# A change to a kernel

A Trainium2 kernel in raw Bass for eight cores. Each change is traced through the code before it is run; then its result is given, and at the end why.

## The inputs

From the reference program:

~~~python
kernel_name = 'mk_dlrm_tower_d1_rec_r8_9814b5'
~~~

The reference program's inputs, by name, type and shape, before any split over the cores:

~~~text
dense_ctx: float32 [2048, 16]
ids: int32 [2048, 40]
tbl_0: float32 [12500, 32]
tbl_1: float32 [1250, 32]
tbl_2: float32 [1000, 32]
tbl_3: float32 [12500, 32]
tbl_4: float32 [125000, 32]
tbl_5: float32 [125000, 32]
tbl_6: float32 [1000, 32]
tbl_7: float32 [125000, 32]
tbl_8: float32 [1250, 32]
tbl_9: float32 [1000, 32]
tbl_10: float32 [12500, 32]
tbl_11: float32 [1250, 32]
tbl_12: float32 [125000, 32]
tbl_13: float32 [12500, 32]
tbl_14: float32 [1250, 32]
tbl_15: float32 [1000, 32]
tbl_16: float32 [12500, 32]
tbl_17: float32 [12500, 32]
tbl_18: float32 [125000, 32]
tbl_19: float32 [12500, 32]
tbl_20: float32 [125000, 32]
tbl_21: float32 [1000, 32]
tbl_22: float32 [1000, 32]
tbl_23: float32 [1000, 32]
tbl_24: float32 [12500, 32]
tbl_25: float32 [12500, 32]
tbl_26: float32 [12500, 32]
tbl_27: float32 [1250, 32]
tbl_28: float32 [1000, 32]
tbl_29: float32 [1000, 32]
tbl_30: float32 [1000, 32]
tbl_31: float32 [12500, 32]
tbl_32: float32 [1000, 32]
tbl_33: float32 [1250, 32]
tbl_34: float32 [12500, 32]
tbl_35: float32 [1000, 32]
tbl_36: float32 [1000, 32]
tbl_37: float32 [1250, 32]
tbl_38: float32 [1000, 32]
tbl_39: float32 [12500, 32]
W_top1: float32 [796, 512]
b_top1: float32 [512]
W_top2: float32 [512, 256]
b_top2: float32 [256]
W_top3: float32 [256, 1]
L0_rec_W: float32 [780, 32, 32]
~~~

## The kernel

This version passes the check below. Lines that stand in the diff are not repeated here, as marked.

~~~python
from contextlib import ExitStack
import numpy as np
import concourse.bass as bass
from concourse import mybir
from concourse.alu_op_type import AluOpType as ALU
F32 = mybir.dt.float32
I32 = mybir.dt.int32
ACT = mybir.ActivationFunctionType
CORES = 8
P = 128
FIELDS = 40
DIM = 32
PER = P // DIM
GROUPS = FIELDS // PER
BATCH = 2048
ROWS = BATCH // CORES
BT = ROWS // P
DENSE = 16
H1, H2 = 512, 256
M1, M2 = H1 // P, H2 // P
KIND = "HHGHGHGGGG"
HOT_AT = [n for n in range(GROUPS) if KIND[n] == "H"]
COLD_AT = [n for n in range(GROUPS) if KIND[n] == "G"]
HOT_GROUPS = len(HOT_AT)
SMALL = (2, 6, 9, 15, 21, 22, 23, 28, 29, 30, 32, 35, 36, 38, 1, 8, 11, 14, 27, 33)[:PER * HOT_GROUPS]
SMALL_ROWS = (1000,) * 14 + (1250,) * 6
HOT = len(SMALL)
GROUP_ROWS = [max(SMALL_ROWS[PER * g:PER * (g + 1)]) for g in range(HOT_GROUPS)]
LOW_BITS = [3 if rows <= 8 * P else 4 for rows in GROUP_ROWS]
LOW = [1 << bits for bits in LOW_BITS]
HIGH = [-(-rows // low) for rows, low in zip(GROUP_ROWS, LOW)]
PARTS = [low * DIM // P for low in LOW]
TABLE_COLS = [PER * low * DIM for low in LOW]
TABLE_AT = [sum(TABLE_COLS[:g]) for g in range(HOT_GROUPS + 1)]
COLD = tuple(f for f in range(FIELDS) if f not in SMALL)
ORDER = [0] * FIELDS
for _i, _n in enumerate(HOT_AT):
    ORDER[PER * _n:PER * (_n + 1)] = SMALL[PER * _i:PER * (_i + 1)]
for _i, _n in enumerate(COLD_AT):
    ORDER[PER * _n:PER * (_n + 1)] = COLD[PER * _i:PER * (_i + 1)]
DIAGONAL = (((0, (1, 2)), (2, (3,)), (3, (0,))), ((1, (2, 3)),))
TILES = 4
def all_units():
    halves = [(n, h) for n in range(GROUPS) for h in range(n)]
    at = [[] for _ in range(GROUPS)]
    waiting = []
    for n in range(GROUPS):
        waiting += [(m, h) for m, h in halves if m == n]
        while len(waiting) > 1:
            two = sorted((waiting.pop(0), waiting.pop(0)), key=lambda x: x[1])
            at[n] += [("quad", two, 0), ("quad", two, 1)]
        if n % 2:
            at[n].append(("diagonal", n - 1))
    for half in waiting:
        at[GROUPS - 1].append(("half", half))
    return at
UNITS_AT = all_units()
UNIT_LIST = [u for us in UNITS_AT for u in us]
UNITS = len(UNIT_LIST)
# ... lines 60 to 66 stand in the diff
    if u >= LAST:
        return ZBLOCKS - 1, DIM * j + PER * (u - LAST)
    r = u % TWO_BLOCKS
    return 2 * (u // TWO_BLOCKS) + j % 2, DIM * (2 * (r % 2) + j // 2) + PER * (r // 2)
FIRST_COL = []
_cols = 0
for _u in UNIT_LIST:
    if _u[0] == "quad":
        FIRST_COL.append(_cols if _u[2] == 0 else FIRST_COL[-1])
        _cols += 2 * P if _u[2] == 1 else 0
    else:
# ... lines 78 to 84 stand in the diff
    unit, out = UNIT_LIST[u], []
    for j in range(TILES):
        i, k = divmod(j, 2)
        if unit[0] == "quad":
            n, h = unit[1][k]
            q = 2 * unit[2] + i
            out.append((FIRST_COL[u] + P * k, [(q, PER * n + q, h, range(PER))]))
        elif unit[0] == "half":
            n, h = unit[1]
            out.append((FIRST_COL[u] + P * j, [(j, PER * n + j, h, range(PER))]))
        else:
            n = unit[1] + i
            out.append((FIRST_COL[u] + P * j, [(q, PER * n + q, n, places) for q, places in DIAGONAL[k]]))
    return out
def last_group(u):
    unit = UNIT_LIST[u]
    if unit[0] == "quad":
        return max(n for n, _ in unit[1])
    return unit[1][0] if unit[0] == "half" else unit[1] + 1
PIECE_ENDS = []
for _p in range(PIECES):
    _want = W_COLS * (_p + 1) // PIECES
    PIECE_ENDS.append(min((end_col(u) for u in range(UNITS) if end_col(u) >= _want), default=W_COLS))
# ... lines 108 to 116 stand in the diff
    products = []
    waiting = []
    layer1 = []
    def slot(*what):
        slots.append(what)
        if what[0] in ("hot", "unit"):
            products.append(what)
        return len(slots) - 1
    def drain_two():
        u = waiting.pop(0)
        waiting.pop(0)
        order.append(("drain_units", u))
        if (u + 2) % TWO_BLOCKS == 0 or u + 2 == UNITS:
            blocks = sorted({z_place(u, j)[0] for j in range(TILES)})
            order.append(("zout", blocks))
            layer1.extend([("rest",)] + [("layer1", k, m) for k in blocks for m in range(M1) if m not in LATE])
    def piece_of_layer1():
        if layer1:
            order.append(layer1.pop(0))
    unit = 0
    for n in range(GROUPS):
        if KIND[n] == "H":
            g = HOT_AT.index(n)
            while len(waiting) > 1:
                drain_two()
            order += [("fill_hot", slot("hot", g, 0)), ("fill_hot", slot("hot", g, 1))]
            s = slot("turn", n)
            for part in range(PARTS[g]):
                order.append(("drain_hot", s, g, part))
                if part + 2 < PARTS[g]:
                    order.append(("fill_hot", slot("hot", g, part + 2)))
            order.append(("out", s, n))
# ... lines 149 to 154 stand in the diff
            continue
        ready = [u for m in range(n + 1) for u in range(UNITS) if u >= unit and UNIT_LIST[u] in UNITS_AT[m]]
        while ready:
            if UNIT_LIST[ready[0]][0] == "quad":
                two = [ready.pop(0), ready.pop(0)]
                order.append(("fill_two", [slot("unit", u) for u in two], two))
            else:
                two = [ready.pop(0)]
                order.append(("fill_one", slot("unit", two[0]), two[0]))
            unit += len(two)
            while len(waiting) > 1:
                drain_two()
            piece_of_layer1()
            piece_of_layer1()
# ... lines 169 to 178 stand in the diff
ORDERED, SLOTS, PRODUCTS = steps()
PRODUCT_OF = {what: i for i, what in enumerate(PRODUCTS)}
PRODUCT_SLOT = [SLOTS.index(what) for what in PRODUCTS]
DRAINS = [x for x in ORDERED if x[0] in ("drain_hot", "drain_units")]
DRAIN_OF = {}
for _i, _x in enumerate(DRAINS):
    if _x[0] == "drain_hot":
        DRAIN_OF[PRODUCT_OF["hot", _x[2], _x[3]]] = _i
    else:
        DRAIN_OF[PRODUCT_OF["unit", _x[1]]] = DRAIN_OF[PRODUCT_OF["unit", _x[1] + 1]] = _i
DRAIN_OF_UNITS = {x[1]: i for i, x in enumerate(DRAINS) if x[0] == "drain_units"}
DRAIN_NUMBER = {x[1:]: i for i, x in enumerate(DRAINS)}
# ... lines 191 to 198 stand in the diff
        def ps(name, shape):
            return ctx.enter_context(nc.psum_tensor(name, shape, F32))
# ... lines 201 to 208 stand in the diff
        table = sb("table", [P, TABLE_AT[-1]])
        gathered = sb("gathered", [P, len(COLD_AT), BT, P])
        emb = sb("emb", [P, GROUPS, ROWS])
# ... lines 212 to 219 stand in the diff
        h2 = sb("h2", [P, M2, ROWS])
        y = sb("y_sb", [1, ROWS])
        blank = sb("blank", [P, ROWS])
        blank2 = sb("blank2", [P, 1])
        ident = consts_sb[:, IDENT:IDENT + P]
        sel = consts_sb[:, SEL:SEL + SELS * DIM].rearrange("p (r m) -> p r m", r=SELS)
        fold = consts_sb[:, FOLD:FOLD + DIM]
        row_number = consts_sb[:, ROW:ROW + 1]
        low_number = consts_sb[:, LOWS:LOWS + max(PARTS)]
        b1_sb = consts_sb[:, B1:B1 + M1]
        b2_sb = consts_sb[:, B2:B2 + M2]
        w3_sb = consts_sb[:, W3:W3 + M2]
        t_ps = ps("t_ps", [P, T_RING, TILES, ROWS])
        h1_ps = ps("h1_ps", [P, M1 - len(LATE), ROWS])
        z_ps = ps("z_ps", [P, 2, ROWS])
        idx_loaded = sem("idx_loaded")
        hot_loaded = [sem(f"hot_loaded{g}") for g in range(HOT_GROUPS)]
        consts_loaded = sem("consts_loaded")
        table_loaded = [sem(f"table_loaded{g}") for g in range(HOT_GROUPS)]
        dense_loaded = sem("dense_loaded")
        w_loaded = [sem(f"w_loaded{p}") for p in range(PIECES)]
        w1_loaded = sem("w1_loaded")
        w2_loaded = sem("w2_loaded")
        gather_done = [sem(f"gather_done{i}") for i in range(len(COLD_AT))]
        blank_ready = sem("blank_ready")
        low_ready = sem("low_ready")
        high_ready = sem("high_ready")
        hot_ready = sem("hot_ready")
        t_ready = sem("t_ready")
        p_ready = sem("p_ready")
        drained = sem("drained")
# ... lines 251 to 257 stand in the diff
        y_ready = sem("y_ready")
        y_copied = sem("y_copied")
        y_stored = sem("y_stored")
        block = ctx.enter_context(nc.Block())
        @block.sync
# ... lines 263 to 272 stand in the diff
            def load_weights(p):
                first = PIECE_ENDS[p - 1] if p else 0
                sp.dma_start(w_sb[:, first:PIECE_ENDS[p]], weights[:, first:PIECE_ENDS[p]]).then_inc(w_loaded[p], 16)
            sp.dma_start(idx[:, :, :], ids).then_inc(idx_loaded, 16)
# ... lines 277 to 291 stand in the diff
            for i, n in enumerate(COLD_AT):
                for q in range(PER):
                    k = PER * n + q
                    for t in range(BT):
                        nc.gpsimd.indirect_dma_start(
                            gathered[:, i, t, DIM * q:DIM * (q + 1)], None, tables[ORDER[k]],
                            bass.IndirectOffsetOnAxis(ap=idx[:, t, k:k + 1], axis=0),
                        ).then_inc(gather_done[i], 16)
        @block.tensor
        def _(pe):
            def warm():
                pe.wait_ge(blank_ready, 1)
                for _ in range(WARM):
                    nc.tensor.matmul(z_ps[:, 0, :], blank[:, 0:P], blank[:, :], start=True, stop=True)
            def slot_free(s):
                if s < T_RING:
                    return
# ... lines 309 to 314 stand in the diff
                _, g, part = SLOTS[s]
                slot_free(s)
                if part == 0:
                    pe.wait_ge(table_loaded[g], 16)
                    pe.wait_ge(hot_ready, g + 1)
                for q in range(PER):
                    col = TABLE_AT[g] + LOW[g] * DIM * q + P * part
                    last = nc.tensor.matmul(t_ps[:, s % T_RING, q, :], table[0:HIGH[g], col:col + P],
                                            one_hots[0:HIGH[g], g % 2, q, :], start=True, stop=True)
                last.then_inc(t_ready, 1)
            def drain_hot(s, g, part):
# ... lines 326 to 331 stand in the diff
                    last = nc.tensor.matmul(t_ps[DIM * q:DIM * (q + 1), s % T_RING, 0, :], fold,
                                            prod[:, i % PROD_RING, q, :], start=(part == 0), stop=(part == PARTS[g] - 1))
                last.then_inc(drained, 1)
# ... lines 335 to 341 stand in the diff
                last.then_inc(turned, 1)
            def tile(s, u, j):
                col, fields = tile_pairs(u)[j]
                q, f = fields[0][:2]
# ... lines 346 to 362 stand in the diff
                tile(s[1], u[1], 0)
                tile(s[1], u[1], 2)
                tile(s[0], u[0], 1)
                tile(s[0], u[0], 3).then_inc(t_ready, 1)
                tile(s[1], u[1], 1)
# ... lines 368 to 374 stand in the diff
                if u < LAST:
                    r = u % TWO_BLOCKS // 2
                    for c in range(4):
                        last = nc.tensor.matmul(z_ps[DIM * c:DIM * (c + 1), :, :], sel[:, r, :],
                                                prod[:, i[c // 2] % PROD_RING, 2 * (c % 2):2 * (c % 2) + 2, :],
                                                start=(r == 0), stop=(r == SELS - 1))
                else:
                    for r in range(2):
# ... lines 383 to 417 stand in the diff
                    last = nc.tensor.matmul(t_ps[0:1, s3 % T_RING, 0, :], w3_sb[:, k:k + 1], h2[:, k, :],
                                            start=(k == 0), stop=(k == M2 - 1))
                last.then_inc(y_ready, 1)
            for step, *a in ORDERED:
                if step == "warm":
                    warm()
                elif step == "fill_hot":
                    fill_hot(*a)
                elif step == "drain_hot":
                    drain_hot(*a)
                elif step == "turn":
                    turn(*a)
                elif step == "fill_one":
                    fill_one(*a)
                elif step == "fill_two":
                    fill_two(*a)
                elif step == "drain_units":
# ... lines 435 to 440 stand in the diff
                    layers23(*a)
# ... lines 442 to 468 stand in the diff
            nc.scalar.activation(blank2[:, :], blank[:, 0:1], ACT.Relu)
            act.wait_ge(consts_loaded, 16)
            for step, *a in ORDERED:
                if step == "out":
# ... lines 473 to 515 stand in the diff
                                 (prod[:, i % PROD_RING, :, :], t_ps[:, s % T_RING, :, :]))
                if unit[0] == "quad":
                    h, g = (x[1] for x in unit[1])
                    second = emb[:, h:g + 1:max(g - h, 1), :].unsqueeze(1)
                elif unit[0] == "half":
# ... lines 521 to 528 stand in the diff
                    one_hot(*a)
                elif step == "fill_hot":
                    product(PRODUCT_OF[SLOTS[a[0]]])
                elif step == "fill_one":
                    product(PRODUCT_OF[SLOTS[a[0]]])
# ... lines 534 to 539 stand in the diff
ROW = FOLD + DIM
LOWS = ROW + 1
B1 = LOWS + max(PARTS)
B2 = B1 + M1
W3 = B2 + M2
CONSTS = W3 + M2 + 3
def pair_number(i, j):
    return i * FIELDS - i * (i + 1) // 2 + (j - i - 1)
def pair_of(first, second):
    return pair_number(min(first, second), max(first, second)), first > second
def build(shapes):
    nc = bass.Bass("TRN2", target_bir_lowering=False)
# ... lines 552 to 558 stand in the diff
    from concourse.bass_utils import run_bass_kernel_spmd
    a = {k: np.asarray(v) for k, v in inputs.items()}
    pairs = a["L0_rec_W"]
    turned = pairs.transpose(0, 2, 1)
    weights = np.zeros((PER, DIM, W_COLS // DIM, DIM), np.float32)
    w1 = np.zeros((P, ZBLOCKS, H1), np.float32)
    for u in range(UNITS):
        for j, (col, fields) in enumerate(tile_pairs(u)):
            block, row = z_place(u, j)
            for q, field, h, places in fields:
                for p in places:
# ... lines 570 to 578 stand in the diff
        for p in range(PER):
            consts[DIM * p:DIM * (p + 1), SEL + DIM * r + PER * r + p] = 1.0
    consts[np.arange(P), FOLD + np.arange(P) % DIM] = 1.0
    consts[:, ROW] = np.arange(P)
    for part in range(max(PARTS)):
        consts[:, LOWS + part] = P // DIM * part + np.arange(P) // DIM
    consts[:, B1:B1 + M1] = a["b_top1"].reshape(M1, P).T
    consts[:, B2:B2 + M2] = a["b_top2"].reshape(M2, P).T
    consts[:, W3:W3 + M2] = a["W_top3"].reshape(M2, P).T
    hot_tables = np.zeros((P, TABLE_AT[-1]), np.float32)
    for i, f in enumerate(SMALL):
        g, q = divmod(i, PER)
        rows = np.zeros((HIGH[g] * LOW[g], DIM), np.float32)
        rows[:SMALL_ROWS[i]] = a[f"tbl_{f}"]
        col = TABLE_AT[g] + LOW[g] * DIM * q
        hot_tables[:HIGH[g], col:col + LOW[g] * DIM] = rows.reshape(HIGH[g], LOW[g] * DIM)
# ... lines 595 to 601 stand in the diff
    }
    for f in COLD:
        shared[f"tbl_{f}"] = np.ascontiguousarray(a[f"tbl_{f}"])
    ids = a["ids"][:, list(ORDER)].reshape(CORES, BT, P, FIELDS).transpose(0, 2, 1, 3)
# ... lines 606 to 613 stand in the diff
    return np.concatenate([r.results[c]["y"].reshape(ROWS, 1) for c in range(CORES)])
~~~

## The check

Each version is built for the chip and then run in the instruction-level simulator with its race detector on. The run must end, and the outputs must be finite and agree with the reference within bounds. A version can fail by a data race, a semaphore race, a deadlock, NaN or inf, wrong values, a read of memory that it has not written, or a refusal by the build. The simulator fills memory that was never written with NaN and refuses most reads of bytes that still belong to an earlier tile. The race detector takes semaphore waits and drains, with what follows from them, as order. Queue order serves between TensorE's matmuls and transposes, except in the row-tile case below; on another engine it does not order a compute instruction's write after an earlier compute instruction's read, whatever the distance. It also counts as data races, when nothing orders them, two engines on one PSUM bank and 32-partition quadrant, reads included; two matmuls from different row tiles of one tiling mode into one bank and quadrant; and two Pool instructions in which different Q7 cores both read or both write the same 16 partitions, the cores being counted from each operand's start partition. A wait on an engine's compute instruction covers its earlier compute instructions. Most reads of SBUF or PSUM bytes last written under another tensor's name are refused, padding included.

## Change 1, to the kernel above

~~~diff
--- before.py
+++ after.py
@@ -60,7 +60,6 @@
 TWO_BLOCKS = 2 * P // (TILES * PER)
 LAST = UNITS // TWO_BLOCKS * TWO_BLOCKS
 ZBLOCKS = 2 * (UNITS // TWO_BLOCKS) + 1
-ZDENSE = (UNITS - LAST) * PER
 SELS = P // (4 * PER)
 assert UNITS - LAST == 2
 def z_place(u, j):
@@ -78,7 +77,7 @@
         FIRST_COL.append(_cols)
         _cols += TILES * P
 W_COLS = _cols
-PIECES = 5
+PIECES = 3
 def end_col(u):
     return FIRST_COL[u] + (2 if UNIT_LIST[u][0] == "quad" else TILES) * P
 def tile_pairs(u):
@@ -108,9 +107,11 @@
 PIECE_ENDS[-1] = W_COLS
 PIECE_OF = [min(p for p in range(PIECES) if PIECE_ENDS[p] >= end_col(u)) for u in range(UNITS)]
 T_RING = 3
-PROD_RING = 6
+PROD_RING = 8
 WARM = 8
 LATE = (2, 3)
+MIDDLE = 4
+LAYER2_ORDER = (0, 2, 1, 3)
 def steps():
     order = [("warm",), ("one_hot", 0), ("one_hot", 1)]
     slots = []
@@ -149,6 +150,8 @@
             if g + 2 < HOT_GROUPS:
                 order.append(("one_hot", g + 2))
         else:
+            if n == GROUPS - 1:
+                order.append(("middle", slot("middle")))
             s = slot("turn", n)
             order += [("turn", s, n), ("out", s, n)]
         if n + 1 < GROUPS and KIND[n + 1] == "H" and n < 1:
@@ -169,10 +172,13 @@
             waiting.extend(two)
     while len(waiting) > 1:
         drain_two()
-    order += [x for x in layer1 if x != ("rest",)]
-    late = slot("layer1")
+    last_ones = [x for x in layer1 if x != ("rest",)]
+    early = [x for x in last_ones if x[1] < ZBLOCKS - 1]
+    order[-2:-2] = early
+    order += last_ones[len(early):]
+    late = slot("late")
     before_last = next(i for i, x in enumerate(order) if x == ("zout", [ZBLOCKS - 1])) - 1
-    order[before_last:before_last] = [("late_layer1", late, k, m) for k in range(ZBLOCKS - 1) for m in LATE]
+    order[before_last:before_last] = [("late_layer1", late, k, m) for k in range(MIDDLE, ZBLOCKS - 1) for m in LATE]
     order += [("late_layer1", late, ZBLOCKS - 1, m) for m in LATE]
     order.append(("layers23", slot("layer2"), slot("layer3")))
     return order, slots, products
@@ -191,8 +197,9 @@
 ZOUTS = [x[1] for x in ORDERED if x[0] == "zout"]
 ZOUT_OF = {k: i for i, ks in enumerate(ZOUTS) for k in ks}
 assert [x[2] for x in ORDERED if x[0] == "out"] == list(range(GROUPS))
-assert [x for x in ORDERED if x[0] in ("drain_hot", "drain_units")] == DRAINS
-def tower(nc, ids, hot_ids, consts, hot_tables, dense_t, place, tables, weights, w1, w2, out):
+FIRST_OF_GROUP = [u for u in range(UNITS) if last_group(u) > max([last_group(v) for v in range(u)], default=-1)]
+FIRST_OF_PIECE = [u for u in range(UNITS) if PIECE_OF[u] not in [PIECE_OF[v] for v in range(u)]]
+def tower(nc, ids, hot_ids, consts, hot_tables, dense_w, tables, weights, w1, w2, out):
     with ExitStack() as ctx:
         def sb(name, shape, dt=F32):
             return ctx.enter_context(nc.sbuf_tensor(name, shape, dt))
@@ -201,8 +208,7 @@
         def sem(name):
             return ctx.enter_context(nc.semaphore(name))
         idx = sb("idx", [P, BT, FIELDS], I32)
-        hot_idx = sb("hot_idx", [P, 2, PER * ROWS], I32)
-        low = sb("low", [P, 2, PER * ROWS], I32)
+        low = sb("low", [P, HOT_GROUPS, PER * ROWS], I32)
         high = sb("high", [P, PER * ROWS], I32)
         one_hots = sb("one_hots", [P, 2, PER, ROWS])
         consts_sb = sb("consts_sb", [P, CONSTS])
@@ -212,8 +218,9 @@
         w_sb = sb("w_sb", [P, W_COLS])
         prod = sb("prod", [P, PROD_RING, TILES, ROWS])
         z = sb("z", [P, ZBLOCKS, ROWS])
-        dense = sb("dense", [DENSE, ROWS])
-        place_sb = sb("place_sb", [DENSE, DIM])
+        dense_sb = sb("dense_sb", [DENSE, ROWS + H1])
+        dense, w1_dense = dense_sb[:, 0:ROWS], dense_sb[:, ROWS:]
+        middle_sb = sb("middle_sb", [P, len(LATE), ROWS])
         w1_sb = sb("w1_sb", [P, ZBLOCKS, H1])
         w2_sb = sb("w2_sb", [P, M1, H2])
         h1 = sb("h1", [P, M1, ROWS])
@@ -251,7 +258,11 @@
         turned = sem("turned")
         emb_ready = sem("emb_ready")
         z_out = sem("z_out")
+        middle_ready = sem("middle_ready")
+        middle_out = sem("middle_out")
         h1_ready = sem("h1_ready")
+        late_ready = sem("late_ready")
+        b1_ready = sem("b1_ready")
         a1_ready = sem("a1_ready")
         h2_ready = sem("h2_ready")
         a2_ready = sem("a2_ready")
@@ -263,10 +274,7 @@
         def _(sp):
             def load_hot(g):
                 own = slice(TABLE_AT[g], TABLE_AT[g + 1])
-                if g >= 2:
-                    sp.wait_ge(low_ready, g - 1)
-                    sp.wait_ge(high_ready, g - 1)
-                sp.dma_start(hot_idx[:, g % 2, :], hot_ids[g:g + 1, :].broadcast_to([P, PER * ROWS])).then_inc(hot_loaded[g], 16)
+                sp.dma_start(low[:, g, :], hot_ids[g:g + 1, :].broadcast_to([P, PER * ROWS])).then_inc(hot_loaded[g], 16)
                 if g == 0:
                     sp.dma_start(consts_sb[:, :], consts).then_inc(consts_loaded, 16)
                 sp.dma_start(table[0:HIGH[g], own], hot_tables[0:HIGH[g], own]).then_inc(table_loaded[g], 16)
@@ -277,15 +285,13 @@
             load_hot(0)
             load_hot(1)
             load_weights(0)
-            for p in range(1, PIECES):
-                if p + 1 < HOT_GROUPS:
-                    load_hot(p + 1)
-                load_weights(p)
-                if p == 2:
-                    sp.dma_start(w1_sb[:, :, :], w1).then_inc(w1_loaded, 16)
+            for g in range(2, HOT_GROUPS):
+                load_hot(g)
+            load_weights(1)
+            sp.dma_start(dense_sb[:, :], dense_w).then_inc(dense_loaded, 16)
+            sp.dma_start(w1_sb[:, :, :], w1).then_inc(w1_loaded, 16)
+            load_weights(2)
             sp.dma_start(w2_sb[:, :, :], w2).then_inc(w2_loaded, 16)
-            sp.dma_start(dense[:, :], dense_t).then_inc(dense_loaded, 16)
-            sp.dma_start(place_sb[:, :], place).then_inc(dense_loaded, 16)
         @block.gpsimd
         def _(pool):
             pool.wait_ge(idx_loaded, 16)
@@ -309,6 +315,8 @@
                 what = SLOTS[s - T_RING]
                 if what[0] == "turn":
                     pe.wait_ge(emb_ready, what[1] + 1)
+                elif what[0] == "middle":
+                    pe.wait_ge(middle_out, 1)
                 else:
                     pe.wait_ge(p_ready, PRODUCT_OF[what] + 1)
             def fill_hot(s):
@@ -326,6 +334,7 @@
                 i = PRODUCT_OF["hot", g, part]
                 if part == 0:
                     slot_free(s)
+                if (g, part) == (0, 0):
                     pe.wait_ge(consts_loaded, 16)
                 pe.wait_ge(p_ready, i + 1)
                 for q in range(PER):
@@ -335,7 +344,6 @@
             def turn(s, n):
                 i = COLD_AT.index(n)
                 slot_free(s)
-                pe.wait_ge(consts_loaded, 16)
                 pe.wait_ge(gather_done[i], 16 * PER * BT)
                 for t in range(BT):
                     last = nc.tensor.transpose(t_ps[:, s % T_RING, 0, P * t:P * (t + 1)], gathered[:, i, t, :], ident)
@@ -346,17 +354,22 @@
                 rows = slice(DIM * q, DIM * (q + 1)) if UNIT_LIST[u][0] == "quad" else slice(0, P)
                 return nc.tensor.matmul(t_ps[:, s % T_RING, j, :], w_sb[rows, col:col + P],
                                         emb[rows, f // PER, :], start=True, stop=True)
+            def unit_ready(u):
+                if u in FIRST_OF_PIECE:
+                    pe.wait_ge(w_loaded[PIECE_OF[u]], 16)
+                if u in FIRST_OF_GROUP:
+                    pe.wait_ge(emb_ready, last_group(u) + 1)
             def fill_one(s, u):
-                pe.wait_ge(w_loaded[PIECE_OF[u]], 16)
-                pe.wait_ge(emb_ready, last_group(u) + 1)
+                unit_ready(u)
                 slot_free(s)
                 for j in range(TILES):
                     last = tile(s, u, j)
                 last.then_inc(t_ready, 1)
             def fill_two(s, u):
-                pe.wait_ge(w_loaded[PIECE_OF[u[1]]], 16)
-                pe.wait_ge(emb_ready, last_group(u[1]) + 1)
-                slot_free(s[0])
+                unit_ready(u[0])
+                unit_ready(u[1])
+                if s[0] >= T_RING and not SLOTS[s[0] - T_RING][0] == SLOTS[s[1] - T_RING][0] == "unit":
+                    slot_free(s[0])
                 slot_free(s[1])
                 tile(s[0], u[0], 0)
                 tile(s[0], u[0], 2)
@@ -368,7 +381,6 @@
                 tile(s[1], u[1], 3).then_inc(t_ready, 1)
             def drain_units(u):
                 i = PRODUCT_OF["unit", u], PRODUCT_OF["unit", u + 1]
-                pe.wait_ge(consts_loaded, 16)
                 if u % TWO_BLOCKS == 0 and u:
                     pe.wait_ge(z_out, u // TWO_BLOCKS)
                 pe.wait_ge(p_ready, i[1] + 1)
@@ -383,35 +395,54 @@
                         for j in range(TILES):
                             last = nc.tensor.matmul(z_ps[DIM * j:DIM * (j + 1), 0, :], sel[:, r, :],
                                                     prod[:, i[r] % PROD_RING, j, :], start=(r == 0), stop=(r == 1))
-                            if r == 0 and j == 0:
-                                pe.wait_ge(dense_loaded, 32)
-                                nc.tensor.matmul(z_ps[0:DIM, 0, :], place_sb[:, :], dense[:, :], start=False, stop=False)
                 last.then_inc(drained, 1)
             def layer1(k, m):
                 if m == 0:
+                    pe.wait_ge(z_out, ZOUT_OF[k] + 1)
+                if (k, m) == (0, 0):
                     pe.wait_ge(w1_loaded, 16)
-                    pe.wait_ge(z_out, ZOUT_OF[k] + 1)
+                    pe.wait_ge(dense_loaded, 16)
+                    for i in range(M1 - len(LATE)):
+                        nc.tensor.matmul(h1_ps[:, i, :], w1_dense[:, P * i:P * (i + 1)], dense,
+                                         start=(i == 0), stop=False, skip_group_check=True)
                 last = nc.tensor.matmul(h1_ps[:, m, :], w1_sb[:, k, P * m:P * (m + 1)], z[:, k, :],
-                                        start=(k == 0 and m == 0), stop=(k == ZBLOCKS - 1), skip_group_check=True)
+                                        start=False, stop=(k == ZBLOCKS - 1), skip_group_check=True)
                 if k == ZBLOCKS - 1 and m == M1 - len(LATE) - 1:
                     last.then_inc(h1_ready, 1)
+            def middle(s):
+                slot_free(s)
+                for i, m in enumerate(LATE):
+                    nc.tensor.matmul(t_ps[:, s % T_RING, i, :], w1_dense[:, P * m:P * (m + 1)], dense,
+                                     start=(i == 0), stop=False, skip_group_check=True)
+                for k in range(MIDDLE):
+                    for i, m in enumerate(LATE):
+                        last = nc.tensor.matmul(t_ps[:, s % T_RING, i, :], w1_sb[:, k, P * m:P * (m + 1)], z[:, k, :],
+                                                start=False, stop=(k == MIDDLE - 1), skip_group_check=True)
+                last.then_inc(middle_ready, 1)
             def late_layer1(s, k, m):
-                if (k, m) == (0, LATE[0]):
+                i = LATE.index(m)
+                if (k, i) == (MIDDLE, 0):
                     slot_free(s)
-                last = nc.tensor.matmul(t_ps[:, s % T_RING, m - LATE[0], :], w1_sb[:, k, P * m:P * (m + 1)], z[:, k, :],
-                                        start=(k == 0 and m == LATE[0]), stop=(k == ZBLOCKS - 1), skip_group_check=True)
-                if (k, m) == (ZBLOCKS - 1, M1 - 1):
-                    last.then_inc(h1_ready, 1)
+                    for j in range(len(LATE)):
+                        nc.tensor.matmul(t_ps[:, s % T_RING, j, :], ident, middle_sb[:, j, :],
+                                         start=(j == 0), stop=False, skip_group_check=True)
+                last = nc.tensor.matmul(t_ps[:, s % T_RING, i, :], w1_sb[:, k, P * m:P * (m + 1)], z[:, k, :],
+                                        start=False, stop=(k == ZBLOCKS - 1), skip_group_check=True)
+                if (k, m) == (ZBLOCKS - 1, LATE[-1]):
+                    last.then_inc(late_ready, 1)
             def layers23(s2, s3):
                 pe.wait_ge(w2_loaded, 16)
                 slot_free(s2)
                 slot_free(s3)
-                for k in range(M1):
-                    pe.wait_ge(a1_ready, k + 1)
+                for k in LAYER2_ORDER:
+                    if k in LATE:
+                        pe.wait_ge(b1_ready, LATE.index(k) + 1)
+                    else:
+                        pe.wait_ge(a1_ready, k + 1)
                     for m in range(M2):
                         last = nc.tensor.matmul(t_ps[:, s2 % T_RING, 2 * m, :], w2_sb[:, k, P * m:P * (m + 1)], h1[:, k, :],
-                                                start=(k == 0), stop=(k == M1 - 1))
-                        if k == M1 - 1:
+                                                start=(k == LAYER2_ORDER[0]), stop=(k == LAYER2_ORDER[-1]))
+                        if k == LAYER2_ORDER[-1]:
                             last.then_inc(h2_ready, 1)
                 for k in range(M2):
                     pe.wait_ge(a2_ready, k + 1)
@@ -435,6 +466,8 @@
                     drain_units(*a)
                 elif step == "layer1":
                     layer1(*a)
+                elif step == "middle":
+                    middle(*a)
                 elif step == "late_layer1":
                     late_layer1(*a)
                 elif step == "layers23":
@@ -442,27 +475,35 @@
         @block.scalar
         def _(act):
             def emb_out(s, n):
+                done = nc.scalar.copy(emb[:, n, :], t_ps[:, s % T_RING, 0, :])
                 if KIND[n] == "H":
-                    act.wait_ge(drained, DRAIN_NUMBER[s, HOT_AT.index(n), PARTS[HOT_AT.index(n)] - 1] + 1)
+                    done._wait_ge(drained, DRAIN_NUMBER[s, HOT_AT.index(n), PARTS[HOT_AT.index(n)] - 1] + 1)
                 else:
-                    act.wait_ge(turned, COLD_AT.index(n) + 1)
-                nc.scalar.copy(emb[:, n, :], t_ps[:, s % T_RING, 0, :]).then_inc(emb_ready, 1)
+                    done._wait_ge(turned, COLD_AT.index(n) + 1)
+                done.then_inc(emb_ready, 1)
             def zout(blocks):
                 u = TWO_BLOCKS * (blocks[0] // 2 + 1) - 2 if len(blocks) == 2 else LAST
-                act.wait_ge(drained, DRAIN_OF_UNITS[u] + 1)
                 n = len(blocks)
-                nc.scalar.copy(z[:, blocks[0]:blocks[0] + n, :], z_ps[:, 0:n, :]).then_inc(z_out, 1)
-            def layers123(late, s2, s3):
-                for m in range(M1):
-                    act.wait_ge(h1_ready, m // 2 + 1)
-                    source = t_ps[:, late % T_RING, m - LATE[0], :] if m in LATE else h1_ps[:, m, :]
-                    nc.scalar.activation(h1[:, m, :], source, ACT.Relu, bias=b1_sb[:, m:m + 1]).then_inc(a1_ready, 1)
+                done = nc.scalar.copy(z[:, blocks[0]:blocks[0] + n, :], z_ps[:, 0:n, :])
+                done._wait_ge(drained, DRAIN_OF_UNITS[u] + 1)
+                done.then_inc(z_out, 1)
+            def middle(s):
+                done = nc.scalar.copy(middle_sb[:, :, :], t_ps[:, s % T_RING, 0:len(LATE), :])
+                done._wait_ge(middle_ready, 1)
+                done.then_inc(middle_out, 1)
+            def layers123(s2, s3):
+                for m in range(M1 - len(LATE)):
+                    done = nc.scalar.activation(h1[:, m, :], h1_ps[:, m, :], ACT.Relu, bias=b1_sb[:, m:m + 1])
+                    done._wait_ge(h1_ready, 1)
+                    done.then_inc(a1_ready, 1)
                 for m in range(M2):
-                    act.wait_ge(h2_ready, m + 1)
-                    nc.scalar.activation(h2[:, m, :], t_ps[:, s2 % T_RING, 2 * m, :], ACT.Relu,
-                                         bias=b2_sb[:, m:m + 1]).then_inc(a2_ready, 1)
-                act.wait_ge(y_ready, 1)
-                nc.scalar.copy(y[0:1, :], t_ps[0:1, s3 % T_RING, 0, :]).then_inc(y_copied, 1)
+                    done = nc.scalar.activation(h2[:, m, :], t_ps[:, s2 % T_RING, 2 * m, :], ACT.Relu,
+                                                bias=b2_sb[:, m:m + 1])
+                    done._wait_ge(h2_ready, m + 1)
+                    done.then_inc(a2_ready, 1)
+                done = nc.scalar.copy(y[0:1, :], t_ps[0:1, s3 % T_RING, 0, :])
+                done._wait_ge(y_ready, 1)
+                done.then_inc(y_copied, 1)
                 act.wait_ge(y_copied, 1)
                 act.dma_start(out, y[0:1, :]).then_inc(y_stored, 16)
             act.wait_ge(blank_ready, 1)
@@ -473,43 +514,43 @@
                     emb_out(*a)
                 elif step == "zout":
                     zout(*a)
+                elif step == "middle":
+                    middle(*a)
                 elif step == "layers23":
-                    layers123(SLOTS.index(("layer1",)), *a)
+                    layers123(*a)
             act.wait_ge(y_stored, 16)
         @block.vector
         def _(dve):
             def one_hot(g):
-                dve.wait_ge(hot_loaded[g], 16)
                 if g >= 1:
                     dve.wait_ge(hot_ready, g)
-                nc.vector.tensor_scalar(high[:, :], hot_idx[:, g % 2, :], LOW_BITS[g], None,
+                dve.wait_ge(hot_loaded[g], 16)
+                nc.vector.tensor_scalar(high[:, :], low[:, g, :], LOW_BITS[g], None,
                                         ALU.logical_shift_right).then_inc(high_ready, 1)
-                if g >= 2:
-                    dve.wait_ge(p_ready, PRODUCT_OF["hot", g - 2, PARTS[g - 2] - 1] + 1)
-                nc.vector.tensor_scalar(low[:, g % 2, :], hot_idx[:, g % 2, :], LOW[g] - 1, None,
+                dve.wait_ge(high_ready, g + 1)
+                nc.vector.tensor_scalar(low[:, g, :], low[:, g, :], LOW[g] - 1, None,
                                         ALU.bitwise_and).then_inc(low_ready, 1)
                 if g == 0:
                     dve.wait_ge(consts_loaded, 16)
                 if g >= 2:
                     dve.wait_ge(t_ready, PRODUCT_OF["hot", g - 2, PARTS[g - 2] - 1] + 1)
-                dve.wait_ge(high_ready, g + 1)
                 nc.vector.tensor_scalar(one_hots[0:HIGH[g], g % 2, :, :].rearrange("p q b -> p (q b)"),
                                         high[0:HIGH[g], :], row_number[0:HIGH[g]], None, ALU.is_equal).then_inc(hot_ready, 1)
             def product(i):
                 what, s = PRODUCTS[i], PRODUCT_SLOT[i]
-                dve.wait_ge(t_ready, i + 1)
-                if i >= PROD_RING:
-                    dve.wait_ge(drained, DRAIN_OF[i - PROD_RING] + 1)
                 if what[0] == "hot":
-                    product_hot(i, s, *what[1:])
+                    done = product_hot(i, s, *what[1:])
                 else:
-                    product_unit(i, s, what[1])
+                    done = product_unit(i, s, what[1])
+                done._wait_ge(t_ready, i + 1)
+                done.then_inc(p_ready, 1)
             def product_hot(i, s, g, part):
-                dve.wait_ge(low_ready, g + 1)
-                nc.vector.scalar_tensor_tensor(prod[:, i % PROD_RING, :, :].rearrange("p q b -> p (q b)"), low[:, g % 2, :],
-                                               low_number[:, part:part + 1],
-                                               t_ps[:, s % T_RING, :, :].rearrange("p q b -> p (q b)"),
-                                               ALU.is_equal, ALU.mult).then_inc(p_ready, 1)
+                if part == 0:
+                    dve.wait_ge(low_ready, g + 1)
+                return nc.vector.scalar_tensor_tensor(prod[:, i % PROD_RING, :, :].rearrange("p q b -> p (q b)"), low[:, g, :],
+                                                      low_number[:, part:part + 1],
+                                                      t_ps[:, s % T_RING, :, :].rearrange("p q b -> p (q b)"),
+                                                      ALU.is_equal, ALU.mult)
             def product_unit(i, s, u):
                 unit = UNIT_LIST[u]
                 result, first = (x.rearrange("p (i k) b -> p i k b", i=2) for x in
@@ -521,8 +562,13 @@
                     second = emb[:, unit[1][1]:unit[1][1] + 1, :].unsqueeze(1)
                 else:
                     second = emb[:, unit[1]:unit[1] + 2, :].unsqueeze(2)
-                dve.wait_ge(emb_ready, last_group(u) + 1)
-                nc.vector.tensor_tensor(result, first, second.broadcast_to([P, 2, 2, ROWS]), ALU.mult).then_inc(p_ready, 1)
+                return nc.vector.tensor_tensor(result, first, second.broadcast_to([P, 2, 2, ROWS]), ALU.mult)
+            def layer1_out(s):
+                for i, m in enumerate(LATE):
+                    done = nc.vector.tensor_scalar(h1[:, m, :], t_ps[:, s % T_RING, i, :], b1_sb[:, m:m + 1], 0.0,
+                                                   ALU.add, ALU.max)
+                    done._wait_ge(late_ready, 1)
+                    done.then_inc(b1_ready, 1)
             nc.vector.memset(blank[:, :], 0.0).then_inc(blank_ready, 1)
             for step, *a in ORDERED:
                 if step == "one_hot":
@@ -534,6 +580,8 @@
                 elif step == "fill_two":
                     for s in a[0]:
                         product(PRODUCT_OF[SLOTS[s]])
+                elif step == "layers23":
+                    layer1_out(SLOTS.index(("late",)))
 IDENT = 0
 SEL = IDENT + P
 FOLD = SEL + SELS * DIM
@@ -552,7 +600,7 @@
     aps = {k: nc.dram_tensor(k, shape, mybir.dt.from_np(dtype), kind="ExternalInput").ap()
            for k, (shape, dtype) in shapes.items()}
     out = nc.dram_tensor("y", (1, ROWS), F32, kind="ExternalOutput").ap()
-    tower(nc, aps["ids"], aps["hot_ids"], aps["consts"], aps["hot_tables"], aps["dense_t"], aps["place"],
+    tower(nc, aps["ids"], aps["hot_ids"], aps["consts"], aps["hot_tables"], aps["dense_w"],
           {f: aps[f"tbl_{f}"] for f in COLD}, aps["weights"], aps["w1"], aps["w2"], out)
     return nc
 def kernel(**inputs):
@@ -570,9 +618,6 @@
                     k, is_turned = pair_of(ORDER[field], ORDER[PER * h + p])
                     weights[q, :, col // DIM + p, :] = turned[k] if is_turned else pairs[k]
                     w1[row + p, block] = a["W_top1"][k]
-    w1[ZDENSE:ZDENSE + DENSE, ZBLOCKS - 1] = a["W_top1"][-DENSE:]
-    place = np.zeros((DENSE, DIM), np.float32)
-    place[np.arange(DENSE), ZDENSE + np.arange(DENSE)] = 1.0
     consts = np.zeros((P, CONSTS), np.float32)
     consts[np.arange(P), IDENT + np.arange(P)] = 1.0
     for r in range(SELS):
@@ -595,7 +640,6 @@
     shared = {
         "weights": weights.reshape(P, W_COLS),
         "w1": w1,
-        "place": place,
         "consts": consts,
         "hot_tables": hot_tables,
         "w2": np.ascontiguousarray(a["W_top2"].reshape(M1, P, H2).transpose(1, 0, 2)),
@@ -606,8 +650,9 @@
     hot_ids = a["ids"][:, list(SMALL)].reshape(CORES, ROWS, HOT_GROUPS, PER).transpose(0, 2, 3, 1)
     hot_ids = hot_ids.reshape(CORES, HOT_GROUPS, PER * ROWS)
     dense_t = a["dense_ctx"].reshape(CORES, ROWS, DENSE).transpose(0, 2, 1)
+    dense_w = [np.concatenate([dense_t[c], a["W_top1"][-DENSE:]], axis=1) for c in range(CORES)]
     maps = [{**shared, "ids": np.ascontiguousarray(ids[c]), "hot_ids": np.ascontiguousarray(hot_ids[c]),
-             "dense_t": np.ascontiguousarray(dense_t[c])}
+             "dense_w": np.ascontiguousarray(dense_w[c])}
             for c in range(CORES)]
     nc = build({k: (v.shape, v.dtype) for k, v in maps[0].items()})
     r = run_bass_kernel_spmd(nc, maps, core_ids=list(range(CORES)))
~~~

### Trace

1. The diff, hunk by hunk:
   - `ZDENSE` goes, `PIECES` becomes 3, `PROD_RING` 8, and `MIDDLE` and `LAYER2_ORDER` are new.
   - `steps` gains a `middle` slot at n=9, places `early` before the last drain, and limits late k to 4..6.
   - `tower` drops `hot_idx` and widens `low` to one slot per hot group. It merges dense data into `dense_sb`, adds `middle_sb`, and adds five semaphores.
   - SP loses its waits and is reordered.
   - PE thins its waits on consts, weights and emb. Dense matmuls move from `z_ps` to `h1_ps` and `t_ps`.
   - ACT attaches its waits to instructions. DVE drops its `drained` and `emb_ready` waits and takes over the late relu.
   - Host packing changes to match.

2. Unit counts. Halves waiting give units per n: 1, 2, 5, 4, 5, 6, 9, 8, 10 for n=1..9, so UNITS=50, LAST=48, ZBLOCKS=7, and `UNITS - LAST == 2` holds. KIND has four H, so HOT_GROUPS=4 and PARTS=2,2,2,4.

3. Does `prod` still have order between a drain's read and the next write, with `drained` no longer waited on?
   - DVE's write of product i carries `done._wait_ge(t_ready, i + 1)`, raised by PE's fill of i.
   - Fills: unit 0 alone, then 1,2. The hot group at n=3 drains 0,1. Fill 3,4 leaves [2,3,4]; fill 5,6 drains 2,3. At n=9, fill 46,47 drains 44,45, fill 48 drains 46,47, and fill 49 leaves [48,49].
   - At most three units wait, plus the two being filled. Hot keeps two ahead. So the drain of i-8 always stands before fill i on PE. The Trainium skill's TensorE page has matmuls complete in program order, so the t_ready wait covers it.

4. Can PE read `emb` or `w_sb` early, given `unit_ready` waits only at first units?
   - Emb is written in order 0..9 (asserted), and `FIRST_OF_GROUP` catches each new maximum of `last_group`. Later units need no higher count.
   - `PIECE_ENDS` are unit ends, so no unit crosses a piece, and columns rise with u. Each of the three pieces is waited for at its first unit.
   - DVE's removed emb wait follows from t_ready, since PE passed emb_ready before that fill. Closed.

5. Slot reuse in `fill_two`: the skipped `slot_free(s[0])` needs both older slots to be units. The wait for s[1] then asks for a higher p_ready count, which covers s[0]'s product too.

6. Does `middle` read z[0..3], `w1_sb` and `dense_sb` before they are ready? It has no wait of its own for them.
   - Drain of 14,15 happens at fill of 16 (n=5), giving zout [0,1]. The pieces there are `rest` and layer1(0,0), the latter waiting on w1_loaded and dense_loaded at 16.
   - Drain of 30,31 happens at fill 32,33 (n=8), giving zout [2,3] and layer1(2,0), which waits z_out 2. Drain 32 also waits z_out 2. layer1(3,1) is out by fill 36,37.
   - `middle` comes at n=9, after all of these in PE order. Every operand is ready.

7. Is `middle_sb` complete before the identity matmuls of `late_layer1`?
   - Let middle take slot s. Turn is s+1, units 40,41 take s+2 and s+3, and unit 49 takes s+11.
   - `slot_free(s+3)` finds `middle` and waits `middle_out` 1. The skip test fails because "middle" is not "unit", so s+2 waits as well.
   - Late is s+12, with s+9 (unit 47) waited through p_ready. layer2 and layer3 wait on units 48 and 49.

8. Written bits. Each t_ps slot is 4096 bytes, two banks; tiles 0 and 1 share the first.
   - `start=(i == 0)` clears that bank's bits. Tile 1 without start finds its bits clear and overwrites, as the Trainium skill's PSUM page states. All later matmuls add.
   - `h1_ps` is one bank and works alike. The late bank gets start at j=0, identity into both tiles, then k=4,5,6. Blocks 0..3 plus dense came through `middle`, so each block and dense is counted once.
   - layer2's start follows k=0 and its stop k=3 in (0,2,1,3), with tiles 0 and 2 in separate banks.

9. Row tiles: the dense matmuls use K=16 at partition 0, then K=128 follows. Is that two row tiles of one mode? No, the K=16 ones all lie on row tile 0 and the others use the full array. Quad row tiles that used the slot earlier are behind the p_ready wait of `slot_free`.

10. The tail of `order`. After fill 49, `layer1` holds (5,1). The final drain appends drain_units 48 and zout [6], then rest, (6,0), (6,1). `early` is (5,1), set before those two entries. Late (4,..),(5,..) go before drain 48, after layer1(4,0) and (5,0) have waited z_out. Late (6,..) follows layer1(6,0), which waits z_out 4. ACT's zout [6] needs only drain 48. No cycle.

11. `low` in place. DMA fills low[:,g], hot_loaded waited. The high op reads it, `high_ready` g+1 is waited, then the low op overwrites the same elements. `high` reuse waits `hot_ready` g. `one_hots` reuse keeps its t_ready wait. Products wait `low_ready` at part 0. Low slots are never reused, so the dropped p_ready wait has nothing to protect.

12. Final layers. h1_ready rises once, at (6,1), and ACT waits 1. late_ready rises at (6,3), and DVE reads the late bank while ACT reads `h1_ps`, a different bank. DVE writes SBUF fp32 from one PSUM input with a fp32 [P,1] scalar and immediate, which is legal. b1_ready reaches 2 and a1_ready 2. Consts were waited for by DVE in one_hot(0).

13. Removed consts waits on PE: the first hot drain waits, and turn and drain_units come later.

14. Dense and z. `w1` rows formerly dense are zero now. The last z block is still written on all 128 partitions by 32-column `sel`, zeros included, so no NaN. `dense_w` is [16, 768], matching ROWS + H1.

15. Space: prod adds 8192 bytes, dense 1920, middle 2048, low and hot_idx cancel. The total is about 174 KB per partition, well under 208 KiB. PSUM remains 6+1+1=8 banks.

16. Weighing: nothing was found open. The riskiest new access is the late identity matmul on `middle_sb`, closed by `pe.wait_ge(middle_out, 1)` reached through slot s+3. Next is the `prod` ring, closed by the t_ready wait. The forecast is a pass, with a small remainder for `_wait_ge` use and unseen lines.

Verdict before the run: it passes the check (chance of passing: 92 in 100).

### Result

The version passed the check. It also gave the right result on a Trainium2 chip.

## Why change 1 passed

A near version failed with a data race:

~~~text
RaceCondition: Single-core race (core 0)
WRITE(prod) without proper synchronization with prior op READ(prod) which is PE instruction #91, but this WRITE is only synchronized with PE instructions through #90.
Prior Instruction I-288 :  PE Matmult out=[dt.float32@z_ps_set:[[512, 32], [1, 512]]] in=[dt.float32@prod_set:[[6144, 128], [1, 512]], dt.float32@consts_sb_set+160:[[432, 128], [1, 32]]] start_tensor_calc=False stop_tensor_calc=False tile_size=(128, 32) tile_position=(0, 0) 
[cut]
~~~

From that version to this one:

~~~diff
--- before.py
+++ after.py
@@ -108,5 +108,5 @@
 PIECE_OF = [min(p for p in range(PIECES) if PIECE_ENDS[p] >= end_col(u)) for u in range(UNITS)]
 T_RING = 3
-PROD_RING = 6
+PROD_RING = 8
 WARM = 8
 LATE = (2, 3)
~~~

The easiest place to break is reuse of `prod` slots. The change removes `dve.wait_ge(drained, DRAIN_OF[i - PROD_RING] + 1)`, so only `done._wait_ge(t_ready, i + 1)` orders DVE's write after PE's earlier read. That works only if the drain of product i - `PROD_RING` stands before fill i on PE.

Fill 5,6 is issued with units 2, 3 and 4 undrained. Unit 2 is product 6, hot group 2 takes products 7 and 8, and units 3 to 6 are products 9 to 12. Hot products 7 and 8 are already drained, so five products are undrained, but the span from 6 to 12 is seven.

With `PROD_RING = 6`, product 12 lands on product 6's slot, while `drain_units` of 2,3 follows that fill. The message fits: row 6144 is six slots, offset 0 is slot 0, and `consts_sb_set+160` is `sel` with r=1. The writer is not named, but PE's matmuls and transposes counted from the 8 warm ones make #90 the last matmul of fill 5,6. That is where product 12, unit 6's, waits through `t_ready`; the read, #91, is the first matmul of `drain_units` 2,3.

`PROD_RING = 8` sends product 12 to unit 0's slot, drained before hot group 2, and product 14 to unit 2's slot, drained before fill 8,9. The old kernel with 6 was protected by the removed `drained` wait. The deciding rule is the check's: a wait on an engine's compute instruction covers that engine's earlier compute instructions, not later ones.

The trace in hindsight. The forecast was right. Step 3 decided it, and its conclusion for distance 8 holds. Its support is short: "At most three units wait, plus the two being filled" counts five places. Two hot products, 7 and 8, lie between undrained unit 2 and unit 3, so the span at fill 5,6 is products 6 to 12, seven places. By its count a ring of 6 would also do, and the near version shows that it does not.

Recounting the 50 units, the slots in step 7, the order in steps 6 and 10, and the total of about 174 KB in step 15 (174,084 bytes by the printed shapes) confirms them. Step 1 is wrong in one count: the diff adds four semaphores, `middle_ready`, `middle_out`, `late_ready` and `b1_ready`, not five. Nothing in the forecast rests on it. The result settles the doubt over `_wait_ge` and unseen lines for this version.

To carry over. When a direct wait on a ring's reader is replaced by order through a later fill, count every product between the oldest undrained one and the newest filled one, of all kinds, and compare that span with the ring length.
